# A change to a kernel

A Trainium2 kernel in raw Bass. Each change is traced through the code before it is run; then its result is given, and at the end why.

## The inputs

The reference program's inputs, by name, type and shape:

~~~text
x: float32 [1, 1024, 128]
ctx_1024: float32 [1, 6404, 128]
mask_BxSxS2_bk1: bool [1, 1024, 6404]
L0_xattn_Wq: float32 [128, 128]
L0_xattn_bq: float32 [128]
L0_xattn_Wk: float32 [128, 128]
L0_xattn_bk: float32 [128]
L0_xattn_Wv: float32 [128, 128]
L0_xattn_bv: float32 [128]
L0_xattn_Wo: float32 [128, 128]
L0_xattn_bo: float32 [128]
L0_ffn_gate_w: float32 [8, 128]
L0_ffn_w1: float32 [512, 8, 128]
L0_ffn_b1: float32 [8, 512]
L0_ffn_w2: float32 [128, 8, 512]
L0_ffn_b2: float32 [8, 128]
~~~

## The kernel

This version passes the check below. Parts that the changes do not touch are left out, as marked.

~~~python
import concourse.bass as bass
from concourse import mybir
from contextlib import ExitStack
F32 = mybir.dt.float32
BF16 = mybir.dt.bfloat16
U8 = mybir.dt.uint8
U16 = mybir.dt.uint16
I32 = mybir.dt.int32
ACT = mybir.ActivationFunctionType
ALU = mybir.AluOpType
AX = mybir.AxisListType
P = 128
S, D, H = 1024, 128, 16
HD = D // H
S2 = 6404
E, F = 8, 512
QT = S // P
FT = F // P
T = -(-S2 // P)
PAD = T * P - S2
KW = T * P
SCALE = float(HD) ** -0.5
BIG = 2.0 ** 100
# ... lines 24 to 29 stand in the diff
        def sb(name, shape, dt):
            return es.enter_context(nc.sbuf_tensor(name, shape, dt))
        def sem(name):
            return es.enter_context(nc.semaphore(name))
        kparts_dram = nc.dram_tensor("kparts_dram", (3, P, P), BF16, kind="Internal").ap()
        qparts_dram = nc.dram_tensor("qparts_dram", (3, P, S), BF16, kind="Internal").ap()
        mask_u8 = sb("mask_u8", [P, QT, KW], U8)
        ctx_sb = sb("ctx_sb", [P, T, D], F32)
        x_sb = sb("x_sb", [P, QT, D], F32)
        arenaA = sb("arenaA", [P, 4096], F32)
        arenaB = sb("arenaB", [P, 4, 1024], F32)
        qS = sb("qS", [P, H, S], BF16)
        arenaC = sb("arenaC", [P, 1664], F32)
        wT = sb("wT", [P, 4, D], F32)
# ... lines 44 to 46 left out
        w1T = sb("w1T", [P, E, FT, P], F32)
        w2T = sb("w2T", [P, E, FT, D], F32)
        brow = sb("brow", [1, 4, D], F32)
        ones = sb("ones", [P, 512], F32)
        ident = sb("ident", [P, P], F32)
        identb = sb("identb", [P, P], BF16)
        nbig = sb("nbig", [P, P], BF16)
        maskT = sb("maskT", [P, 2, S], BF16)
        stat = sb("stat", [P, 6, QT], F32)
        cbuf = sb("cbuf", [P, D], F32)
        cT = sb("cT", [P, P], F32)
        kres = sb("kres", [P, 2, P], F32)
        kparts = sb("kparts", [P, 3, P], BF16)
        knext = sb("knext", [P, H, P], BF16)
# ... lines 61 to 66 stand in the diff
        hot = sb("hot", [64, 64], F32)
        plan = sb("plan", [1, 72], I32)
        s2row = sb("s2row", [1, P], F32)
# ... lines 70 to 76 left out
        tmax = peak[:, 0:128].rearrange("p (h t) -> p h t", t=QT)
        rmax = peak[:, 768:896].rearrange("p (h t) -> p h t", t=QT)
        mres = peak[:, 128:384].rearrange("p (a k) -> p a k", a=2)
        mparts = peak[:, 384:576].bitcast(BF16).rearrange("p (c k) -> p c k", c=3)
        mpT = peak[:, 576:768].bitcast(BF16).rearrange("p (c k) -> p c k", c=3)
        xn = arenaA[:, 0:1024].rearrange("p (t d) -> p t d", d=D)
# ... lines 83 to 88 stand in the diff
        gate_raw = early[0:E, 1536:1664]
        b1_raw = early[0:E, 1664:2176]
# ... lines 91 to 97 stand in the diff
        x2 = after[:, 0:1024].rearrange("p (t d) -> p t d", d=D)
        xn2 = after[:, 1024:2048].rearrange("p (t d) -> p t d", d=D)
        x2T = after[:, 2048:3072]
        ctxq = after[:, 3072:4096].rearrange("p (t d) -> p t d", d=D)
        ctxqT = after[:, 4096:5120]
# ... lines 103 to 108 stand in the diff
        bank = es.enter_context(nc.psum_tensor("bank", [P, 8, 512], F32))
        maskT_ps = bank[:, 7, :].bitcast(BF16)
        b6 = bank[:, 6, :]
        names = ("x_in w_in row_in gate_in b1_in b2_in w1_in w2_in ctx_in ctxpad mask_in pad const ln "
                 "sqrt xnT_ps xT_sb q_ps q_sb qw qr qzero wt_ps wt_sb wtb_ps wtb_sb "
                 "and_ cs cs_ps cs_sb pl_ps pl_sb plan_ready act_ev pe_w acc0 "
# ... lines 115 to 122 stand in the diff
        def _(sp):
            sp.dma_start(x_sb[:, :, :], x.rearrange("a (p t) d -> p (a t) d", t=QT)).then_inc(s["x_in"], 16)
            for i, w in enumerate((Wq, Wk, Wv, Wo)):
# ... lines 126 to 134 stand in the diff
            sp.wait_ge(s["qzero"], 1)
            for c in range(NC):
                sp.dma_start(qS[c * HD:(c + 1) * HD, :, :],
                             qparts_dram[c // 3, :, :].rearrange("(h d) q -> d h q", d=HD)).then_inc(s["qr"], 16)
            def key_rows(i, chain, written, read, copied):
                sp.wait_ge(chain, i * 4 + 4)
                sp.dma_start(kparts_dram.rearrange("c p k -> p c k"), kparts[:, :, :]).then_inc(written, 16)
                sp.wait_ge(written, i * 16 + 16)
                sp.sem_inc(s["sp_at"], 1)
                sp.wait_ge(copied, i + 1)
                for c in range(NC):
                    sp.dma_start(knext[c * HD:(c + 1) * HD, :, :],
                                 kparts_dram[c % 3, :, :].rearrange("(h d) k -> d h k", d=HD)).then_inc(read, 16)
# ... lines 148 to 171 stand in the diff
            nc.gpsimd.memset(ident[:, :], 0.0).then_inc(s["const"], 1)
            pool.wait_ge(s["const"], 1)
            nc.gpsimd.affine_select(out=ident[:, :], in_=ident[:, :], compare_op=ALU.not_equal, fill=1.0,
                                    base=0, pattern=[[-1, P]], channel_multiplier=1).then_inc(s["const"], 1)
            nc.gpsimd.memset(ones[:, :], 1.0).then_inc(s["const"], 1)
            nc.gpsimd.memset(s2row[:, :], float(S2)).then_inc(s["const"], 1)
            pool.wait_ge(s["const"], 4)
            nc.gpsimd.tensor_copy(identb[:, :], ident[:, :]).then_inc(s["const"], 1)
            nc.gpsimd.memset(nbig[:, :], 0.0).then_inc(s["const"], 1)
            nc.gpsimd.memset(tri[:, :], 1.0).then_inc(s["const"], 1)
            pool.wait_ge(s["const"], 7)
            nc.gpsimd.affine_select(out=nbig[:, :], in_=nbig[:, :], compare_op=ALU.not_equal, fill=-BIG,
                                    base=0, pattern=[[-1, P]], channel_multiplier=1).then_inc(s["const"], 1)
            nc.gpsimd.affine_select(out=tri[:, :], in_=tri[:, :], compare_op=ALU.is_gt, fill=0.0,
                                    base=0, pattern=[[1, 64]], channel_multiplier=-1).then_inc(s["const"], 1)
            nc.gpsimd.iota(iota_s[:, :], [[1, 64]], base=0, channel_multiplier=0,
                           allow_small_or_imprecise_dtypes=True).then_inc(s["const"], 1)
            nc.gpsimd.iota(iota_p[:, :], [[0, 1]], base=0, channel_multiplier=1,
                           allow_small_or_imprecise_dtypes=True).then_inc(s["const"], 1)
            nc.gpsimd.iota(iota_e[:, :], [[0, QT], [1, E]], base=0, channel_multiplier=0,
                           allow_small_or_imprecise_dtypes=True).then_inc(s["const"], 1)
            nc.gpsimd.memset(mask_u8[:, :, 0:PAD], 1).then_inc(s["pad"], 1)
            nc.gpsimd.memset(ctx_sb[:, 0, :], 0.0).then_inc(s["ctxpad"], 1)
            pool.wait_ge(s["ctxpad"], 1)
            pool.dma_start(ctx_sb[PAD:P, 0, :], ctx_in[0, 0:P - PAD, :]).then_inc(s["ctx_in"], 16)
            nc.gpsimd.memset(qS[64:P, :, :].bitcast(F32), 0.0).then_inc(s["qzero"], 1)
# ... lines 198 to 213 stand in the diff
                pool.wait_ge(ct, i + 1)
# ... lines 215 to 226 stand in the diff
            c = [0]
            def step(ins):
                c[0] += 1
                ins.then_inc(done, 1)
                dve.wait_ge(done, c[0])
            mean, var, root, inv, t1 = (stat[:, k, :] for k in range(5))
            step(nc.vector.tensor_reduce(mean, xin, axis=AX.X, op=ALU.add))
# ... lines 234 to 245 left out
        def parts3(dve, dst, src, res, chain, base):
            nc.vector.tensor_copy(dst[0], src).then_inc(chain, 1)
            dve.wait_ge(chain, base + 1)
            nc.vector.tensor_tensor(res[0], src, dst[0], ALU.subtract).then_inc(chain, 1)
            dve.wait_ge(chain, base + 2)
            nc.vector.tensor_copy(dst[1], res[0]).then_inc(chain, 1)
            dve.wait_ge(chain, base + 3)
            nc.vector.tensor_tensor(dst[2], res[0], dst[1], ALU.subtract).then_inc(chain, 1)
        @block.vector
        def _(dve):
            dve.wait_ge(s["x_in"], 16)
            layer_norm(dve, x_sb[:, :, :], xn, sq, s["ln"], s["sqrt"])
            for k in range(2):
                dve.wait_ge(s["xnT_ps"], k + 1)
                nc.vector.tensor_copy(xT[:, 512 * k:512 * k + 512], bank[:, k, :]).then_inc(s["xT_sb"], 1)
# ... lines 261 to 276 stand in the diff
                dve.wait_ge(s["and_"], c)
                nc.vector.tensor_tensor(av[:, :, 0:w], av[:, :, 0:w], av[:, :, w:2 * w], ALU.bitwise_and).then_inc(s["and_"], 1)
                c += 1
            dve.wait_ge(s["and_"], c)
            ab = and_acc[:, :].bitcast(U8).rearrange("p (t b) -> p t b", b=P)[:, :, 0:4]
            nc.vector.tensor_reduce(cnt4[:, :], ab, axis=AX.X, op=ALU.add).then_inc(s["pl_sb"], 1)
            dve.wait_ge(s["pl_ps"], 1)
            nc.vector.tensor_scalar(tcol[0:T, 0:1], b6[0:T, 0:1], 4.0 * P - 0.5, None, ALU.is_lt).then_inc(s["pl_sb"], 1)
            dve.wait_ge(s["pl_ps"], 2)
            nc.vector.tensor_copy(tcol[0:T, 1:2], b6[0:T, 1:2]).then_inc(s["pl_sb"], 1)
            dve.wait_ge(s["pl_sb"], 3)
# ... lines 288 to 295 stand in the diff
            dve.wait_ge(s["cs_ps"], 2)
            nc.vector.tensor_copy(vsrow[:, :], b6[0:1, 256:384]).then_inc(s["cs_sb"], 1)
# ... lines 298 to 341 stand in the diff
                key_parts(i, s["ct"], s["ctsb"], s["kv"], s["kch"])
            def key_copy(i):
                dve.wait_ge(s["kr"], i * 144 + 144)
                nc.vector.tensor_copy(kcur[:, :, :], knext[:, :, :]).then_inc(s["kc"], 1)
# ... lines 346 to 348 left out
            def value_copy():
                nc.vector.tensor_copy(vcur[:, :, 0:HD], b6[:, 2 * P:3 * P].rearrange("p (h d) -> p h d", d=HD)).then_inc(s["vc"], 1)
            def add(i, k):
                dve.wait_ge(s["pv"], i * 8 + k + 3)
                dve.wait_ge(s["ac"], i * 8 + k + 2)
# ... lines 354 to 360 stand in the diff
            value_copy()
            mask_copy(0)
            with dve.Fori(0, n) as i:
                for k in range(8):
                    if k >= 1:
                        add(i, k - 1)
# ... lines 367 to 370 left out
                    if k == 6:
                        dve.wait_ge(s["qk"], i * 16 + 16)
                        key_copy(i + 1)
                add(i, 7)
                value_copy()
            dve.wait_ge(s["ac"], n * 8 + 2)
            nc.vector.memset(stat[:, 5, :], 0.0).then_inc(s["fin_x"], 1)
            for hf in range(2):
# ... lines 379 to 385 stand in the diff
                if hf:
                    dve.wait_ge(s["u_dve"], 5)
                nc.vector.tensor_scalar(flag, U[:, :, HD], 0.0, None, ALU.is_equal).then_inc(s["u_dve"], 1)
                dve.wait_ge(s["u_dve"], c0 + 1)
                nc.vector.scalar_tensor_tensor(weight, flag, float(S2), U[:, :, HD], ALU.mult, ALU.add).then_inc(s["u_dve"], 1)
                for t in range(4):
                    last = nc.vector.tensor_tensor(tmp[:, H * t:H * t + H, :], over(flag)[:, H * t:H * t + H, :],
                                                   vsumB[:, :].rearrange("p (h c) -> p h c", c=HD), ALU.mult)
                last.then_inc(s["u_dve"], 1)
                dve.wait_ge(s["u_dve"], c0 + 3)
                nc.vector.tensor_tensor(cq, tmp, U[:, :, 0:HD], ALU.add)
                nc.vector.reciprocal(inv, weight).then_inc(s["u_dve"], 1)
                dve.wait_ge(s["u_dve"], c0 + 4)
                nc.vector.tensor_tensor(cq, cq, over(inv), ALU.mult).then_inc(s["u_dve"], 1)
# ... lines 400 to 438 left out
            for k in range(2):
                dve.wait_ge(s["gT_ps"], k + 1)
                nc.vector.tensor_copy(epi_e[:, 512 * k:512 * k + 512], bank[0:E, k, :]).then_inc(s["gT_sb"], 1)
            dve.wait_ge(s["b2ps"], 1)
            nc.vector.tensor_tensor(x2, x2, bank[:, 2:4, :].rearrange("p a (t d) -> p (a t) d", d=D), ALU.add).then_inc(s["yacc"], 1)
            for e in range(E):
                for t in range(QT):
                    dve.wait_ge(s["yps"], e * QT + t + 1)
                    dve.wait_ge(s["yacc"], max(1, (e - 1) * QT + t + 2))
                    last = nc.vector.scalar_tensor_tensor(x2[:, t, :], bank[:, 6 + t % 2, 0:P], ge[9][:, t, e:e + 1], x2[:, t, :],
# ... lines 449 to 454 stand in the diff
            nc.scalar.activation(wT[:, :, :], bank[:, 4, :].rearrange("p (a b) -> p a b", a=4), ACT.Copy).then_inc(s["wt_sb"], 1)
# ... lines 456 to 465 stand in the diff
            with act.Fori(0, n) as i:
                for u in range(16):
                    act.wait_ge(s["qk"], i * 16 + u + 1)
# ... lines 469 to 476 stand in the diff
                for k in range(2 * FT):
                    c = e * 2 * FT + k
                    act.wait_ge(s["hps"], c + 1)
                    if e >= 2 and k == 0:
                        act.wait_ge(s["yps"], (e - 1) * QT)
                    nc.scalar.activation(hT[:, e % 2, k // 2, 512 * (k % 2):512 * (k % 2) + 512], bank[:, 4 + c % 2, :],
                                         ACT.Gelu_apprx_tanh, bias=b1T[:, k // 2, e:e + 1]).then_inc(s["hact"], 1)
        @block.tensor
        def _(pe):
            mm = nc.tensor.matmul
            pe.wait_ge(s["const"], 12)
# ... lines 488 to 498 left out
            for k in range(2):
                pe.wait_ge(s["xT_sb"], k + 1)
                mm(bank[:, 2 + k, :], wT[:, 0, :], xT[:, 512 * k:512 * k + 512], start=True, stop=False)
                last = mm(bank[:, 2 + k, :], brow[0:1, 0, :], ones[0:1, :], start=False, stop=True)
            last.then_inc(s["q_ps"], 1)
            pe.wait_ge(s["gate_in"], 16)
            pe.wait_ge(s["b1_in"], 16)
            last = nc.tensor.transpose(bank[:, 5, 0:E], gate_raw[:, :], ident[0:E, 0:E])
            for a in range(FT):
# ... lines 508 to 523 stand in the diff
            mm(b6[0:T, 1:2], tri[0:T, 0:T], tcol[0:T, 0:1], start=True, stop=True).then_inc(s["pl_ps"], 1)
# ... lines 525 to 530 stand in the diff
            mm(b6[0:1, 256:384], csT[:, :], wT[:, 2, :], start=True, stop=True).then_inc(s["cs_ps"], 1)
            pe.wait_ge(s["cs_sb"], 3)
            mm(b6[:, 384:512], ones[0:1, 0:P], vsrow[0:1, :], start=True, stop=False)
            mm(b6[:, 384:512], s2row[0:1, :], brow[0:1, 2, :], start=False, stop=True).then_inc(s["cs_ps"], 1)
            pe.wait_ge(s["cs_sb"], 4)
            pe.wait_ge(s["plan_ready"], 1)
            pe.wait_ge(s["pl_sb"], 5)
            n = pe.value_load(plan[0:1, 64:65], min_val=1, max_val=T)
            def project(i, cb, ct, ctsb, kv, values):
                pe.wait_ge(cb, i + 1)
                nc.tensor.transpose(b6[:, 0:P], cbuf[:, :], ident[:, :]).then_inc(ct, 1)
                pe.wait_ge(ctsb, i + 1)
                mm(b6[:, P:2 * P], wT[:, 1, :], cT[:, :], start=True, stop=False)
                last = mm(b6[:, P:2 * P], brow[0:1, 1, :], ones[0:1, 0:P], start=False, stop=True)
                if values:
                    mm(b6[:, 2 * P:3 * P], cT[:, :], wT[:, 2, :], start=True, stop=False)
# ... lines 547 to 578 stand in the diff
            def scores(i, u, ui, tile_of):
                pe.wait_ge(s["ex"], i * 16 + ui + 1)
                kk = u // 2
                for a in range(2):
# ... lines 583 to 585 left out
                    last = mm(o, kcur[:, h, :], qS[:, h, cols], start=False, stop=True)
                last.then_inc(s["qk"], 1)
            def mask_turn(i):
                pe.wait_ge(s["mb"], i + 1)
                for t in range(QT):
                    last = nc.tensor.transpose(maskT_ps[:, t * P:(t + 1) * P], mbf[:, t, :], identb[:, :])
# ... lines 592 to 598 stand in the diff
            scores(0, 1, 1, 0)
            with pe.Fori(0, n) as i:
                for k in range(8):
# ... lines 602 to 607 left out
                    pe.wait_ge(s["ac"], i * 8 + k + 1)
                    if k == 0:
                        pe.wait_ge(s["vc"], i + 1)
                    for j in range(4):
                        last = mm(bank[32 * j:32 * j + 32, 4 + k % 2, :], vcur[:, 4 * (k // 2) + j, :],
                                  arenaB[:, (2 * k + j // 2) % 4, 512 * (j % 2):512 * (j % 2) + 512], start=True, stop=True,
                                  tile_position=(0, 32 * j))
                    last.then_inc(s["pv"], 1)
                    if k == 1:
# ... lines 617 to 622 stand in the diff
                for t in range(4):
                    for gg in range(4):
                        q = (4 * hf + t) * P
                        last = nc.tensor.transpose(bank[:, 4 * hf + t, gg * P:(gg + 1) * P], accU[:, gg, q:q + P], ident[:, :])
                last.then_inc(s["u_ps"], 1)
            for t in range(QT):
                pe.wait_ge(s["u_dve"], 5 * (t // 4) + 5)
# ... lines 630 to 641 stand in the diff
                if t % 4 == 3:
                    last.then_inc(s["x2T_ps"], 1)
            pe.wait_ge(s["x2T_sb"], 2)
            for t in range(QT):
                last = mm(bank[:, 2, t * E:(t + 1) * E], x2T[:, t * P:(t + 1) * P], gateT[:, :], start=True, stop=True)
            last.then_inc(s["lg"], 1)
            def up(e):
                for k in range(2 * FT):
                    c = e * 2 * FT + k
                    if c >= 2:
                        pe.wait_ge(s["hact"], c - 1)
                    mm(bank[:, 4 + c % 2, :], w1T[:, e, k // 2, :], x2T[:, 512 * (k % 2):512 * (k % 2) + 512],
                       start=True, stop=True).then_inc(s["hps"], 1)
# ... lines 655 to 696 left out
~~~

## The check

Each version is built for the chip and then run in the instruction-level simulator with its race detector on. The run must end, and the outputs must be finite and agree with the reference within bounds. A version can fail by a data race, a semaphore race, a deadlock, NaN or inf, wrong values, a read of memory that it has not written, or a refusal by the build. The simulator fills memory that was never written with NaN and refuses most reads of bytes that still belong to an earlier tile.

## Change 1, to the kernel above

~~~diff
--- before.py
+++ after.py
@@ -24,6 +24,9 @@
 EPS = 1e-5
 GATE_STEPS = 18
 NC = 9
+CHUNKS = -(-T // 4)
+BOUND = 40.0
+CTX_CUTS = [(1, 12), (12, 24), (24, 36), (36, T)]
 SHIFT_ROW = 96
 def build(nc, x, ctx_in, mask, Wq, bq, Wk, bk, Wv, bv, Wo, bo, gate_w, w1, b1, w2, b2, out):
     with ExitStack() as es:
@@ -61,6 +64,9 @@
         vcur = sb("vcur", [P, H, 32], F32)
         cnt4 = sb("cnt4", [P, T], F32)
         tcol = sb("tcol", [64, 4], F32)
+        headsel = sb("headsel", [P, H], F32)
+        norms = sb("norms", [H, 24], F32)
+        bound = sb("bound", [1, 4], F32)
         tri = sb("tri", [64, 64], F32)
         iota_s = sb("iota_s", [64, 64], F32)
         iota_p = sb("iota_p", [64, 1], F32)
@@ -83,6 +89,7 @@
         sq = arenaA[:, 1024:2048].rearrange("p (t d) -> p t d", d=D)
         qres = [arenaA[:, 1024:2048]]
         qparts = arenaA[:, 2048:3584].bitcast(BF16).rearrange("p (c q) -> p c q", c=3)
+        ctx_cT = w2T[:, :, :, :].rearrange("p e a d -> p (e a d)")[:, 0:1024].rearrange("p (b k) -> p b k", b=2)
         early = w2T[:, :, :, :].rearrange("p e a d -> p (e a d)")
         xT = early[:, 0:1024]
         wraw = early[:, 1024:1536].rearrange("p (a d) -> p a d", a=4)
@@ -91,7 +98,7 @@
         and_acc = arenaC[:, 0:KW // 4].bitcast(I32)
         kcur = arenaC[:, 0:1024].bitcast(BF16).rearrange("p (h k) -> p h k", h=H)
         mbf = arenaC[:, 1024:1536].bitcast(BF16).rearrange("p (t k) -> p t k", t=QT)
-        w2raw = arenaA[:, :].rearrange("p (e f) -> p e f", e=E)
+        w2raw = qS[:, 0:8, :].rearrange("p h q -> p (h q)").bitcast(F32).rearrange("p (e f) -> p e f", e=E)
         accU = arenaA[:, :].rearrange("p (g q) -> p g q", g=4)
         w1raw = arenaB[:, :, :].rearrange("p a (e d) -> p a e d", e=E)
         after = ctx_sb[:, :, :].rearrange("p t d -> p (t d)")
@@ -103,6 +110,7 @@
         sq2 = after[:, 5120:6144].rearrange("p (t d) -> p t d", d=D)
         g = after[:, 5120:5888].rearrange("p (a b) -> p a b", a=12)
         epi_e = after[0:E, 3072:4096]
+        squares = early[:, 2176:3200].rearrange("p (b k) -> p b k", b=2)
         hT = mask_u8[:, :, :].rearrange("p t k -> p (t k)").bitcast(F32)[:, 0:8192].rearrange(
             "p (b t q) -> p b t q", b=2, t=FT)
         maskw = mask_u8[:, :, :].bitcast(I32)
@@ -115,8 +123,9 @@
                  "m_cb m_ct m_ctsb m_kv m_kch m_kw m_kr m_kc m_mb m_qk m_red m_max m_fin m_finT m_finsb shift "
                  "cb ct ctsb kv kch kw kr kc vc mb mt mc qk ex pv ac "
                  "u_ps u_dve cq_ps cq_sb at_ps x2s ln2 sqrt2 x2T_ps x2T_sb lg gt gtexp gT_ps gT_sb "
-                 "hps hact yps yacc b2ps moe outs kinit vinit fin_x sp_at pool_at").split()
+                 "hps hact yps yacc b2ps moe outs kinit vinit fin_x sp_at pool_at dve_at pe_at hs qn_ps qn kn_ps kn bd bd_ps bd_sqrt bd_row kones sqr cc_ps cc_sb kk_ps qk_end").split()
         s = {n: sem(n) for n in names}
+        ctx_in_s = [sem(f"ctx_in{k}") for k in range(len(CTX_CUTS))]
         mask_in = [sem(f"mask_in{t}") for t in range(QT)]
         block = es.enter_context(nc.Block())
         @block.sync
@@ -126,9 +135,9 @@
                 sp.dma_start(wraw[:, i, :], w).then_inc(s["w_in"], 16)
             for i, b in enumerate((bq, bk, bv, bo)):
                 sp.dma_start(brow[0:1, i, :], b.rearrange("(a n) -> a n", a=1)).then_inc(s["row_in"], 16)
-            m = mask.rearrange("a (p t) k -> p (a t) k", t=QT)
-            for t in range(QT):
-                sp.dma_start(mask_u8[:, t, PAD:KW], m[:, t, :]).then_inc(mask_in[t], 16)
+            c = ctx_in[0, P - PAD:S2, :].rearrange("(t p) d -> p t d", p=P)
+            for k, (t0, t1) in enumerate(CTX_CUTS):
+                sp.dma_start(ctx_sb[:, t0:t1, :], c[:, t0 - 1:t1 - 1, :]).then_inc(ctx_in_s[k], 16)
             sp.wait_ge(s["q_sb"], 4)
             sp.dma_start(qparts_dram.rearrange("c p q -> p c q"), qparts[:, :, :]).then_inc(s["qw"], 16)
             sp.wait_ge(s["qw"], 16)
@@ -148,24 +157,30 @@
             sp.wait_ge(s["plan_ready"], 1)
             n = sp.value_load(plan[0:1, 64:65], min_val=1, max_val=T)
             sp.wait_ge(s["kinit"], 1)
-            with sp.Fori(0, n + 1) as i:
-                key_rows(i, s["m_kch"], s["m_kw"], s["m_kr"], s["m_kc"])
-            sp.wait_ge(s["m_kr"], n * 144 + 144)
-            sp.sem_inc(s["sp_at"], 1)
-            for c in range(3):
-                sp.wait_ge(s["m_finsb"], 1)
-                sp.dma_start(qS[SHIFT_ROW + c:SHIFT_ROW + c + 1, :, :].rearrange("a h (t q) -> a (h t) q", q=P),
-                             mpT[:, c, :]).then_inc(s["shift"], 16)
+            general = sp.value_load(plan[0:1, 65:66], min_val=0, max_val=1)
+            with sp.If(general):
+                with sp.Fori(0, n + 1) as i:
+                    key_rows(i, s["m_kch"], s["m_kw"], s["m_kr"], s["m_kc"])
+                sp.wait_ge(s["m_kr"], n * 144 + 144)
+                sp.sem_inc(s["sp_at"], 1)
+                for c in range(3):
+                    sp.wait_ge(s["m_finsb"], 1)
+                    sp.dma_start(qS[SHIFT_ROW + 1 + c:SHIFT_ROW + 2 + c, :, :].rearrange("a h (t q) -> a (h t) q", q=P),
+                                 mpT[:, c, :]).then_inc(s["shift"], 16)
             with sp.Fori(0, n + 1) as i:
                 key_rows(i, s["kch"], s["kw"], s["kr"], s["kc"])
+            sp.wait_ge(s["ac"], n * 8 + 2)
+            sp.sem_inc(s["sp_at"], 1)
+            sp.wait_ge(s["vc"], n + 1)
+            sp.sem_inc(s["sp_at"], 1)
+            sp.wait_ge(s["qk_end"], 1)
+            sp.dma_start(w1raw, w1.rearrange("(a p) e d -> p a e d", p=P)).then_inc(s["w1_in"], 16)
+            sp.dma_start(w2raw, w2).then_inc(s["w2_in"], 16)
             sp.wait_ge(s["yacc"], E * QT + 1)
             sp.dma_start(out.rearrange("a (p t) d -> p (a t) d", t=QT), x2).then_inc(s["outs"], 16)
             sp.wait_ge(s["outs"], 16)
         @block.gpsimd
         def _(pool):
-            pool.dma_start(ctx_sb[:, 1:T, :], ctx_in[0, S2 - (T - 1) * P:S2, :].rearrange("(t p) d -> p t d", p=P)
-                           ).then_inc(s["ctx_in"], 16)
-            pool.dma_start(w1raw, w1.rearrange("(a p) e d -> p a e d", p=P)).then_inc(s["w1_in"], 16)
             pool.dma_start(gate_raw[:, :], gate_w).then_inc(s["gate_in"], 16)
             pool.dma_start(b1_raw[:, :], b1).then_inc(s["b1_in"], 16)
             pool.dma_start(b2_sb[:, :], b2).then_inc(s["b2_in"], 16)
@@ -198,16 +213,14 @@
             pool.wait_ge(s["qzero"], 1)
             nc.gpsimd.memset(knext[64:P, :, :].bitcast(F32), 0.0).then_inc(s["qzero"], 1)
             pool.wait_ge(s["qzero"], 2)
-            nc.gpsimd.memset(knext[SHIFT_ROW:SHIFT_ROW + 3, :, :], 1.0).then_inc(s["kinit"], 1)
-            pool.wait_ge(s["kinit"], 1)
+            nc.gpsimd.memset(knext[SHIFT_ROW:SHIFT_ROW + 4, :, :], 1.0).then_inc(s["kones"], 1)
+            pool.wait_ge(s["kones"], 1)
+            nc.gpsimd.memset(qS[SHIFT_ROW:SHIFT_ROW + 1, :, :], 1.0).then_inc(s["qzero"], 1)
+            pool.wait_ge(s["qzero"], 3)
             nc.gpsimd.memset(vcur[:, :, :], 0.0).then_inc(s["qzero"], 1)
-            pool.wait_ge(s["qzero"], 3)
+            pool.wait_ge(s["qzero"], 4)
             nc.gpsimd.memset(vcur[:, :, HD:HD + 1], 1.0).then_inc(s["vinit"], 1)
-            pool.wait_ge(s["wtb_sb"], 8)
-            pool.wait_ge(s["qw"], 16)
-            pool.dma_start(w2raw, w2.rearrange("d e f -> d e f")).then_inc(s["w2_in"], 16)
             pool.wait_ge(s["plan_ready"], 1)
-            pool.wait_ge(s["ctx_in"], 32)
             n = pool.value_load(plan[0:1, 64:65], min_val=1, max_val=T)
             def tile_in(i, cb, ct, mb, mask_used, per_tile):
                 tile = pool.value_load(plan[0:1, bass.ds(i, 1)], min_val=0, max_val=T - 1)
@@ -215,12 +228,14 @@
                 nc.gpsimd.tensor_copy(cbuf[:, :], ctx_sb[:, bass.ds(tile, 1), :].rearrange("p a d -> p (a d)")).then_inc(cb, 1)
                 pool.wait_ge(mask_used, i * per_tile + 1)
                 nc.gpsimd.tensor_copy(mbf[:, :, :], mask_u8[:, :, bass.ds(tile * P, P)]).then_inc(mb, 1)
-            with pool.Fori(0, n + 1) as i:
-                tile_in(i, s["m_cb"], s["m_ct"], s["m_mb"], s["m_qk"], 16)
-            pool.wait_ge(s["m_ct"], n + 2)
-            pool.sem_inc(s["pool_at"], 1)
-            pool.wait_ge(s["m_mb"], n + 1)
-            pool.sem_inc(s["pool_at"], 1)
+            general = pool.value_load(plan[0:1, 65:66], min_val=0, max_val=1)
+            with pool.If(general):
+                with pool.Fori(0, n + 1) as i:
+                    tile_in(i, s["m_cb"], s["m_ct"], s["m_mb"], s["m_qk"], 16)
+                pool.wait_ge(s["m_ct"], n + 2)
+                pool.sem_inc(s["pool_at"], 1)
+                pool.wait_ge(s["m_mb"], n + 1)
+                pool.sem_inc(s["pool_at"], 1)
             with pool.Fori(0, n + 1) as i:
                 tile_in(i, s["cb"], s["ct"], s["mb"], s["mt"], 1)
         def layer_norm(dve, xin, xout, scratch, done, sqrt_done):
@@ -261,16 +276,30 @@
             dve.wait_ge(s["q_ps"], 1)
             qp = bank[:, 2:4, :].rearrange("p a b -> p (a b)")
             parts3(dve, [qparts[:, k, :] for k in range(3)], qp, [qres[0]], s["q_sb"], 0)
+            dve.wait_ge(s["const"], 12)
+            nc.vector.tensor_reduce(headsel[:, :], ident[:, :].rearrange("p (h d) -> p h d", d=HD), axis=AX.X, op=ALU.add).then_inc(s["hs"], 1)
+            dve.wait_ge(s["qn_ps"], 1)
+            nc.vector.tensor_reduce(norms[:, 16:18], bank[0:H, 6:8, :], axis=AX.X, op=ALU.max).then_inc(s["qn"], 1)
+            def key_norms(c):
+                dve.wait_ge(s["kn_ps"], c + 1)
+                nc.vector.tensor_reduce(norms[:, c:c + 1], bank[0:H, 2 + c % 2, 0:min(512, KW - 512 * c)], axis=AX.X, op=ALU.max).then_inc(s["kn"], 1)
             dve.wait_ge(s["pad"], 1)
             dve.wait_ge(mask_in[0], 16)
             for t in range(1, QT):
                 dve.wait_ge(mask_in[t], 16)
                 if t > 1:
                     dve.wait_ge(s["and_"], t - 1)
+                for k in range(2 * t - 2, 2 * t if t < QT - 1 else CHUNKS):
+                    key_norms(k)
                 nc.vector.tensor_tensor(and_acc[:, :], maskw[:, 0, :] if t == 1 else and_acc[:, :], maskw[:, t, :],
                                         ALU.bitwise_and).then_inc(s["and_"], 1)
             c = QT - 1
             w = P // 4
+            dve.wait_ge(s["kn"], CHUNKS)
+            nc.vector.tensor_reduce(norms[:, 18:19], norms[:, 0:CHUNKS], axis=AX.X, op=ALU.max).then_inc(s["bd"], 1)
+            nc.vector.tensor_reduce(norms[:, 19:20], norms[:, 16:18], axis=AX.X, op=ALU.max).then_inc(s["bd"], 1)
+            dve.wait_ge(s["bd"], 2)
+            nc.vector.tensor_tensor(norms[:, 20:21], norms[:, 18:19], norms[:, 19:20], ALU.mult).then_inc(s["bd"], 1)
             av = and_acc[:, :].rearrange("p (t w) -> p t w", w=w)
             while w > 1:
                 w //= 2
@@ -288,8 +317,14 @@
             nc.vector.tensor_scalar(hot[0:T, :], iota_s[0:T, :], tcol[0:T, 1:2], tcol[0:T, 0:1], ALU.is_equal, ALU.mult).then_inc(s["pl_sb"], 1)
             dve.wait_ge(s["pl_ps"], 3)
             nc.vector.tensor_copy(plan[0:1, 0:64], b6[0:1, 64:128]).then_inc(s["pl_sb"], 1)
-            nc.vector.tensor_scalar(plan[0:1, 64:65], b6[0:1, 128:129], 1.0, None, ALU.max).then_inc(s["plan_ready"], 1)
-            dve.wait_ge(s["ctx_in"], 32)
+            nc.vector.tensor_scalar(plan[0:1, 64:65], b6[0:1, 128:129], 1.0, None, ALU.max).then_inc(s["pl_sb"], 1)
+            dve.wait_ge(s["bd_ps"], 1)
+            nc.vector.tensor_reduce(bound[:, 0:1], bank[0:1, 4, 0:H], axis=AX.X, op=ALU.max).then_inc(s["bd"], 1)
+            dve.wait_ge(s["bd_sqrt"], 1)
+            nc.vector.tensor_scalar(bound[:, 2:3], bound[:, 1:2], BOUND / SCALE, None, ALU.is_le).then_inc(s["bd"], 1)
+            dve.wait_ge(s["bd"], 5)
+            nc.vector.tensor_scalar(plan[0:1, 65:66], bound[:, 2:3], -1.0, 1.0, ALU.mult, ALU.add).then_inc(s["bd"], 1)
+            nc.vector.scalar_tensor_tensor(bound[:, 3:4], bound[:, 1:2], -1.0, bound[:, 2:3], ALU.mult, ALU.mult).then_inc(s["plan_ready"], 1)
             nc.vector.tensor_reduce(csum[:, :], ctx_sb[:, :, :].rearrange("p t d -> p d t"), axis=AX.X, op=ALU.add).then_inc(s["cs_sb"], 1)
             dve.wait_ge(s["cs_ps"], 1)
             nc.vector.tensor_copy(csT[:, :], b6[:, 200:201]).then_inc(s["cs_sb"], 1)
@@ -298,44 +333,51 @@
             dve.wait_ge(s["cs_ps"], 3)
             nc.vector.tensor_copy(vsumB[:, :], b6[:, 384:512]).then_inc(s["cs_sb"], 1)
             dve.wait_ge(s["plan_ready"], 1)
+            dve.wait_ge(s["bd_row"], 1)
+            dve.wait_ge(s["kones"], 1)
+            nc.vector.tensor_copy(knext[SHIFT_ROW:SHIFT_ROW + 1, :, :].rearrange("p h k -> p (h k)"), bank[SHIFT_ROW:SHIFT_ROW + 1, 7, 0:1].broadcast_to([1, H * P])).then_inc(s["kinit"], 1)
             n = dve.value_load(plan[0:1, 64:65], min_val=1, max_val=T)
-            nc.vector.memset(rmax[:, :, :], -4.0 * BIG).then_inc(s["m_max"], 1)
             def key_parts(i, ct, ctsb, kv, kch):
                 dve.wait_ge(ct, i + 2)
                 nc.vector.tensor_copy(cT[:, :], b6[:, 0:P]).then_inc(ctsb, 1)
                 dve.wait_ge(kv, i + 1)
                 parts3(dve, [kparts[:, k, :] for k in range(3)], b6[:, P:2 * P], [kres[:, 0, :]], kch, i * 4)
-            dve.sem_inc(s["m_kc"], 1)
-            dve.sem_inc(s["m_red"], 2)
-            def key_parts_max(i):
-                key_parts(i, s["m_ct"], s["m_ctsb"], s["m_kv"], s["m_kch"])
-            key_parts_max(0)
-            with dve.Fori(0, n) as i:
-                dve.wait_ge(s["m_kr"], i * 144 + 144)
-                dve.wait_ge(s["m_qk"], i * 16 + 1)
-                nc.vector.tensor_copy(kcur[:, :, :], knext[:, :, :]).then_inc(s["m_kc"], 1)
-                for u in range(16):
-                    t, hh = u // 2, u % 2
-                    dve.wait_ge(s["m_qk"], i * 16 + u + 2)
-                    if u == 0:
-                        dve.wait_ge(s["m_max"], i + 1)
-                    nc.vector.tensor_reduce(tmax[:, 8 * hh:8 * hh + 8, t], bank[:, 2 * hh:2 * hh + 2, :].rearrange("p a (h k) -> p (a h) k", k=P),
-                                            axis=AX.X, op=ALU.max).then_inc(s["m_red"], 1)
-                    if u == 3:
-                        dve.wait_ge(s["m_kw"], i * 16 + 16)
-                        key_parts_max(i + 1)
-                dve.wait_ge(s["m_red"], i * 16 + 18)
-                nc.vector.tensor_tensor(rmax[:, :, :], rmax[:, :, :], tmax[:, :, :], ALU.max).then_inc(s["m_max"], 1)
-            dve.wait_ge(s["m_max"], n + 1)
-            m2 = rmax[:, :, :].rearrange("p h t -> p (h t)")
-            nc.vector.tensor_scalar(mres[:, 0, :], m2, -BIG / 4, -1.0, ALU.max, ALU.mult).then_inc(s["m_fin"], 1)
-            dve.wait_ge(s["m_fin"], 1)
-            parts3(dve, [mparts[:, k, :] for k in range(3)], mres[:, 0, :], [mres[:, 1, :]], s["m_fin"], 1)
-            dve.wait_ge(s["m_finT"], 1)
-            nc.vector.tensor_copy(mpT[:, :, :], bank[:, 0, 0:192].bitcast(BF16).rearrange("p (c q) -> p c q", c=3)).then_inc(s["m_finsb"], 1)
-            dve.wait_ge(s["m_kr"], n * 144 + 144)
-            dve.wait_ge(s["shift"], 48)
-            dve.wait_ge(s["wtb_ps"], 16)
+            general = dve.value_load(plan[0:1, 65:66], min_val=0, max_val=1)
+            with dve.If(general):
+                nc.vector.memset(rmax[:, :, :], -4.0 * BIG).then_inc(s["m_max"], 1)
+                dve.sem_inc(s["m_kc"], 1)
+                dve.sem_inc(s["m_red"], 2)
+                def key_parts_max(i):
+                    key_parts(i, s["m_ct"], s["m_ctsb"], s["m_kv"], s["m_kch"])
+                key_parts_max(0)
+                with dve.Fori(0, n) as i:
+                    dve.wait_ge(s["m_kr"], i * 144 + 144)
+                    dve.wait_ge(s["m_qk"], i * 16 + 1)
+                    nc.vector.tensor_copy(kcur[:, :, :], knext[:, :, :]).then_inc(s["m_kc"], 1)
+                    for u in range(16):
+                        t, hh = u // 2, u % 2
+                        dve.wait_ge(s["m_qk"], i * 16 + u + 2)
+                        if u == 0:
+                            dve.wait_ge(s["m_max"], i + 1)
+                        nc.vector.tensor_reduce(tmax[:, 8 * hh:8 * hh + 8, t], bank[:, 2 * hh:2 * hh + 2, :].rearrange("p a (h k) -> p (a h) k", k=P),
+                                                axis=AX.X, op=ALU.max).then_inc(s["m_red"], 1)
+                        if u == 3:
+                            dve.wait_ge(s["m_kw"], i * 16 + 16)
+                            key_parts_max(i + 1)
+                    dve.wait_ge(s["m_red"], i * 16 + 18)
+                    nc.vector.tensor_tensor(rmax[:, :, :], rmax[:, :, :], tmax[:, :, :], ALU.max).then_inc(s["m_max"], 1)
+                dve.wait_ge(s["m_max"], n + 1)
+                m2 = rmax[:, :, :].rearrange("p h t -> p (h t)")
+                nc.vector.tensor_scalar(mres[:, 0, :], m2, -BIG / 4, -1.0, ALU.max, ALU.mult).then_inc(s["m_fin"], 1)
+                dve.wait_ge(s["m_fin"], 1)
+                parts3(dve, [mparts[:, k, :] for k in range(3)], mres[:, 0, :], [mres[:, 1, :]], s["m_fin"], 1)
+                dve.wait_ge(s["m_finT"], 1)
+                nc.vector.tensor_copy(mpT[:, :, :], bank[:, 0, 0:192].bitcast(BF16).rearrange("p (c q) -> p c q", c=3)).then_inc(s["m_finsb"], 1)
+                dve.wait_ge(s["m_kr"], n * 144 + 144)
+                dve.wait_ge(s["shift"], 48)
+                dve.wait_ge(s["m_kw"], n * 16 + 16)
+                dve.sem_inc(s["dve_at"], 1)
+            dve.wait_ge(s["qw"], 16)
             nc.vector.memset(arenaA[:, :], 0.0).then_inc(s["ac"], 1)
             dve.sem_inc(s["kc"], 1)
             def parts(i):
@@ -354,7 +396,6 @@
                 a = accU[:, k // 2, 512 * (k % 2):512 * (k % 2) + 512]
                 nc.vector.tensor_tensor(a, bank[:, 4 + k % 2, :], a, ALU.add).then_inc(s["ac"], 1)
             dve.sem_inc(s["ac"], 1)
-            dve.wait_ge(s["m_kw"], n * 16 + 16)
             parts(0)
             key_copy(0)
             dve.wait_ge(s["vinit"], 1)
@@ -379,7 +420,7 @@
                 dve.wait_ge(s["u_ps"], hf + 1)
                 U = bank[:, 4 * hf:4 * hf + 4, :].rearrange("p t (k c) -> p (t k) c", c=32)
                 c0 = 5 * hf
-                flag, weight, inv, tmp = (arenaB[:, 2 + (k == 3), 64 * (k % 3):64 * (k % 3) + (512 if k == 3 else 64)] for k in range(4))
+                flag, weight, inv, tmp = (after[:, 5120 + 64 * k:5120 + 64 * k + (512 if k == 3 else 64)] for k in range(4))
                 cq = ctxq[:, 4 * hf:4 * hf + 4, :].rearrange("p t (h c) -> p (t h) c", c=HD)
                 tmp = tmp.rearrange("p (k c) -> p k c", c=HD)
                 over = lambda a: a.rearrange("p (k a) -> p k a", a=1).broadcast_to([P, 64, HD])
@@ -449,6 +490,9 @@
                                                           ALU.mult, ALU.add).then_inc(s["yacc"], 1)
         @block.scalar
         def _(act):
+            m = mask.rearrange("a (p t) k -> p (a t) k", t=QT)
+            for t in range(QT):
+                act.dma_start(mask_u8[:, t, PAD:KW], m[:, t, :]).then_inc(mask_in[t], 16)
             act.wait_ge(s["ln"], 6)
             nc.scalar.activation(stat[:, 2, :], stat[:, 1, :], ACT.Sqrt).then_inc(s["sqrt"], 1)
             act.wait_ge(s["wt_ps"], 1)
@@ -456,10 +500,24 @@
             act.wait_ge(s["wt_ps"], 2)
             nc.scalar.activation(gateT[:, :], bank[:, 5, 0:E], ACT.Copy).then_inc(s["wt_sb"], 1)
             nc.scalar.activation(b1T[:, :, :], bank[:, 5, 64:64 + FT * E].rearrange("p (a e) -> p a e", a=FT), ACT.Copy).then_inc(s["wt_sb"], 1)
-            for k in range(16):
-                act.wait_ge(s["wtb_ps"], k + 1)
-                dst = w1T[:, k % 8, :, :] if k < 8 else w2T[:, k - 8, :, :]
-                nc.scalar.activation(dst, bank[:, 4 + k % 2, :].rearrange("p (a b) -> p a b", a=FT), ACT.Copy).then_inc(s["wtb_sb"], 1)
+            act.wait_ge(s["q_sb"], 2)
+            for k in range(2):
+                nc.scalar.activation(squares[:, k, :], bank[:, 2 + k, :], ACT.Square).then_inc(s["sqr"], 1)
+            for c in range(CHUNKS + 1):
+                if c < CHUNKS:
+                    w = min(512, KW - 512 * c)
+                    act.wait_ge(s["cc_ps"], c + 1)
+                    nc.scalar.activation(ctx_cT[:, c % 2, 0:w], bank[:, c % 2, 0:w], ACT.Copy).then_inc(s["cc_sb"], 1)
+                if c >= 1:
+                    w = min(512, KW - 512 * (c - 1))
+                    act.wait_ge(s["kk_ps"], c)
+                    if c < 3:
+                        act.wait_ge(s["qn_ps"], 1)
+                    else:
+                        act.wait_ge(s["kn_ps"], c - 2)
+                    nc.scalar.activation(squares[:, (c - 1) % 2, 0:w], bank[:, 6 + (c - 1) % 2, 0:w], ACT.Square).then_inc(s["sqr"], 1)
+            act.wait_ge(s["bd"], 4)
+            nc.scalar.activation(bound[:, 1:2], bound[:, 0:1], ACT.Sqrt, scale=1.01).then_inc(s["bd_sqrt"], 1)
             act.wait_ge(s["plan_ready"], 1)
             n = act.value_load(plan[0:1, 64:65], min_val=1, max_val=T)
             act.sem_inc(s["ex"], 2)
@@ -469,8 +527,13 @@
                     act.wait_ge(s["pv"], i * 8 + u // 2 + 1)
                     nc.scalar.activation(arenaB[:, u % 4, :], bank[:, 2 * (u % 2):2 * (u % 2) + 2, :].rearrange("p a b -> p (a b)"),
                                          ACT.Exp, scale=SCALE).then_inc(s["ex"], 1)
-            act.wait_ge(s["ln2"], 6)
-            nc.scalar.activation(stat[:, 2, :], stat[:, 1, :], ACT.Sqrt).then_inc(s["sqrt2"], 1)
+            for k in range(16):
+                act.wait_ge(s["wtb_ps"], k + 1)
+                dst = w1T[:, k % 8, :, :] if k < 8 else w2T[:, k - 8, :, :]
+                nc.scalar.activation(dst, bank[:, 6 + k % 2, :].rearrange("p (a b) -> p a b", a=FT), ACT.Copy).then_inc(s["wtb_sb"], 1)
+                if k == 7:
+                    act.wait_ge(s["ln2"], 6)
+                    nc.scalar.activation(stat[:, 2, :], stat[:, 1, :], ACT.Sqrt).then_inc(s["sqrt2"], 1)
             act.wait_ge(s["gt"], 2)
             nc.scalar.activation(g[:, 1, :], g[:, 0, :], ACT.Exp).then_inc(s["gtexp"], 1)
             for e in range(E):
@@ -508,16 +571,39 @@
                 last = nc.tensor.transpose(bank[:, 5, 64 + a * E:64 + (a + 1) * E], b1_raw[:, a * P:(a + 1) * P], ident[0:E, 0:E])
             last.then_inc(s["wt_ps"], 1)
             pe.wait_ge(s["wt_sb"], 3)
-            pe.wait_ge(s["w1_in"], 16)
-            for k in range(16):
-                if k >= 2:
-                    pe.wait_ge(s["wtb_sb"], k - 1)
-                if k == 8:
-                    pe.wait_ge(s["w2_in"], 16)
-                for a in range(FT):
-                    src = w1raw[:, a, k, :] if k < 8 else w2raw[:, k - 8, a * P:(a + 1) * P]
-                    last = nc.tensor.transpose(bank[:, 4 + k % 2, a * P:(a + 1) * P], src, ident[:, :])
-                last.then_inc(s["wtb_ps"], 1)
+            pe.wait_ge(s["hs"], 1)
+            for k in range(2):
+                pe.wait_ge(s["sqr"], k + 1)
+                last = mm(bank[0:H, 6 + k, :], headsel[:, :], squares[:, k, :], start=True, stop=True)
+            last.then_inc(s["qn_ps"], 1)
+            pe.wait_ge(s["qn"], 1)
+            pe.wait_ge(s["q_sb"], 4)
+            pe.wait_ge(s["ctx_in"], 16)
+            cuts = {t0: k for k, (t0, _) in enumerate(CTX_CUTS)}
+            for c in range(CHUNKS + 2):
+                if c < CHUNKS:
+                    tiles = range(4 * c, min(4 * c + 4, T))
+                    if c >= 2:
+                        pe.wait_ge(s["cc_sb"], c - 1)
+                    for t in tiles:
+                        if t in cuts:
+                            pe.wait_ge(ctx_in_s[cuts[t]], 16)
+                        last = nc.tensor.transpose(bank[:, c % 2, (t - 4 * c) * P:(t - 4 * c + 1) * P], ctx_sb[:, t, :], ident[:, :])
+                    last.then_inc(s["cc_ps"], 1)
+                if 1 <= c <= CHUNKS:
+                    w = min(512, KW - 512 * (c - 1))
+                    pe.wait_ge(s["cc_sb"], c)
+                    if c >= 3:
+                        pe.wait_ge(s["sqr"], c)
+                    mm(bank[:, 6 + (c - 1) % 2, 0:w], wT[:, 1, :], ctx_cT[:, (c - 1) % 2, 0:w], start=True, stop=False)
+                    mm(bank[:, 6 + (c - 1) % 2, 0:w], brow[0:1, 1, :], ones[0:1, 0:w], start=False, stop=True).then_inc(s["kk_ps"], 1)
+                if c >= 2:
+                    w = min(512, KW - 512 * (c - 2))
+                    pe.wait_ge(s["sqr"], c + 1)
+                    if c >= 4:
+                        pe.wait_ge(s["kn"], c - 3)
+                    mm(bank[0:H, 2 + (c - 2) % 2, 0:w], headsel[:, :], squares[:, (c - 2) % 2, 0:w], start=True, stop=True).then_inc(s["kn_ps"], 1)
+            pe.wait_ge(s["sqr"], CHUNKS + 2)
             pe.wait_ge(s["pl_sb"], 1)
             mm(b6[0:T, 0:1], cnt4[:, :], ones[:, 0:1], start=True, stop=True).then_inc(s["pl_ps"], 1)
             pe.wait_ge(s["pl_sb"], 2)
@@ -525,6 +611,10 @@
             pe.wait_ge(s["pl_sb"], 4)
             mm(b6[0:1, 64:128], iota_p[0:T, :], hot[0:T, :], start=True, stop=True)
             mm(b6[0:1, 128:129], tcol[0:T, 0:1], ones[0:T, 0:1], start=True, stop=True).then_inc(s["pl_ps"], 1)
+            pe.wait_ge(s["bd"], 3)
+            mm(bank[0:1, 4, 0:H], norms[:, 20:21], ident[0:H, 0:H], start=True, stop=True).then_inc(s["bd_ps"], 1)
+            pe.wait_ge(s["plan_ready"], 1)
+            mm(bank[:, 7, 0:1], ones[0:1, 0:P], bound[0:1, 3:4], start=True, stop=True).then_inc(s["bd_row"], 1)
             pe.wait_ge(s["cs_sb"], 1)
             mm(b6[:, 200:201], csum[:, :], ones[:, 0:1], start=True, stop=True).then_inc(s["cs_ps"], 1)
             pe.wait_ge(s["cs_sb"], 2)
@@ -547,32 +637,36 @@
                     last = mm(b6[:, 2 * P:3 * P], ones[0:1, 0:P], brow[0:1, 2, :], start=False, stop=True)
                 last.then_inc(kv, 1)
             pe.wait_ge(s["qr"], 16 * NC)
-            pe.wait_ge(s["qzero"], 1)
-            pe.sem_inc(s["m_ct"], 1)
-            pe.sem_inc(s["m_qk"], 1)
-            project(0, s["m_cb"], s["m_ct"], s["m_ctsb"], s["m_kv"], False)
-            with pe.Fori(0, n) as i:
-                pe.wait_ge(s["m_kc"], i + 2)
-                pe.wait_ge(s["m_mb"], i + 1)
-                for u in range(16):
-                    t, hh = u // 2, u % 2
-                    pe.wait_ge(s["m_red"], i * 16 + u + 1)
-                    for a in range(2):
-                        o = bank[:, 2 * hh + a, :]
-                        mm(o, nbig[:, :], mbf[:, t, :].rearrange("p (a k) -> p a k", a=1).broadcast_to([P, 4, P]), start=True, stop=False)
-                        for b in range(4):
-                            h = 8 * hh + 4 * a + b
-                            last = mm(o[:, b * P:(b + 1) * P], qS[:, h, t * P:(t + 1) * P], kcur[:, h, :], start=False, stop=(b == 3))
-                    last.then_inc(s["m_qk"], 1)
-                    if u == 3:
-                        pe.wait_ge(s["m_kch"], i * 4 + 4)
-                        project(i + 1, s["m_cb"], s["m_ct"], s["m_ctsb"], s["m_kv"], False)
-            pe.wait_ge(s["m_fin"], 5)
-            pt = bank[:, 0, 0:192].bitcast(BF16)
-            for c in range(3):
-                last = nc.tensor.transpose(pt[:, c * P:(c + 1) * P], mparts[:, c, :], identb[:, :])
-            last.then_inc(s["m_finT"], 1)
-            pe.wait_ge(s["m_kch"], n * 4 + 4)
+            pe.wait_ge(s["qzero"], 4)
+            general = pe.value_load(plan[0:1, 65:66], min_val=0, max_val=1)
+            with pe.If(general):
+                pe.sem_inc(s["m_ct"], 1)
+                pe.sem_inc(s["m_qk"], 1)
+                project(0, s["m_cb"], s["m_ct"], s["m_ctsb"], s["m_kv"], False)
+                with pe.Fori(0, n) as i:
+                    pe.wait_ge(s["m_kc"], i + 2)
+                    pe.wait_ge(s["m_mb"], i + 1)
+                    for u in range(16):
+                        t, hh = u // 2, u % 2
+                        pe.wait_ge(s["m_red"], i * 16 + u + 1)
+                        for a in range(2):
+                            o = bank[:, 2 * hh + a, :]
+                            mm(o, nbig[:, :], mbf[:, t, :].rearrange("p (a k) -> p a k", a=1).broadcast_to([P, 4, P]), start=True, stop=False)
+                            for b in range(4):
+                                h = 8 * hh + 4 * a + b
+                                last = mm(o[:, b * P:(b + 1) * P], qS[:, h, t * P:(t + 1) * P], kcur[:, h, :], start=False, stop=(b == 3))
+                        last.then_inc(s["m_qk"], 1)
+                        if u == 3:
+                            pe.wait_ge(s["m_kch"], i * 4 + 4)
+                            project(i + 1, s["m_cb"], s["m_ct"], s["m_ctsb"], s["m_kv"], False)
+                pe.wait_ge(s["m_fin"], 5)
+                pt = bank[:, 0, 0:192].bitcast(BF16)
+                for c in range(3):
+                    last = nc.tensor.transpose(pt[:, c * P:(c + 1) * P], mparts[:, c, :], identb[:, :])
+                last.then_inc(s["m_finT"], 1)
+                pe.wait_ge(s["m_kch"], n * 4 + 4)
+                pe.wait_ge(s["shift"], 48)
+                pe.sem_inc(s["pe_at"], 1)
             pe.sem_inc(s["ct"], 1)
             pe.sem_inc(s["pv"], 2)
             pe.sem_inc(s["mt"], 1)
@@ -592,7 +686,6 @@
                 last.then_inc(s["mt"], 1)
             project(0, s["cb"], s["ct"], s["ctsb"], s["kv"], True)
             mask_turn(0)
-            pe.wait_ge(s["shift"], 48)
             pe.wait_ge(s["kc"], 2)
             pe.wait_ge(s["mc"], 1)
             scores(0, 0, 0, 0)
@@ -617,6 +710,7 @@
                         pe.wait_ge(s["kch"], i * 4 + 4)
                         project(i + 1, s["cb"], s["ct"], s["ctsb"], s["kv"], True)
                         mask_turn(i + 1)
+            nc.tensor.matmul(b6[0:1, 508:509], ones[0:1, 0:1], ones[0:1, 0:1], start=True, stop=True).then_inc(s["qk_end"], 1)
             pe.wait_ge(s["ac"], n * 8 + 2)
             pe.wait_ge(s["vc"], n + 1)
             for hf in range(2):
@@ -630,12 +724,26 @@
                 last = nc.tensor.transpose(bank[:, t // 4, (t % 4) * P:(t % 4 + 1) * P], ctxq[:, t, :], ident[:, :])
                 if t % 4 == 3:
                     last.then_inc(s["cq_ps"], 1)
+            def expert_weights():
+                pe.wait_ge(s["w1_in"], 16)
+                for k in range(16):
+                    if k >= 2:
+                        pe.wait_ge(s["wtb_sb"], k - 1)
+                    if k == 0:
+                        pe.wait_ge(s["u_dve"], 10)
+                    if k == 8:
+                        pe.wait_ge(s["w2_in"], 16)
+                    for a in range(FT):
+                        src = w1raw[:, a, k, :] if k < 8 else w2raw[:, k - 8, a * P:(a + 1) * P]
+                        last = nc.tensor.transpose(bank[:, 6 + k % 2, a * P:(a + 1) * P], src, ident[:, :])
+                    last.then_inc(s["wtb_ps"], 1)
             for t in range(QT):
                 pe.wait_ge(s["cq_sb"], t // 4 + 1)
                 o = bank[:, 2 + t // 4, (t % 4) * P:(t % 4 + 1) * P]
                 mm(o, ctxqT[:, t * P:(t + 1) * P], wT[:, 3, :], start=True, stop=False)
                 last = mm(o, ones[0:1, 0:P], brow[0:1, 3, :], start=False, stop=True)
             last.then_inc(s["at_ps"], 1)
+            expert_weights()
             pe.wait_ge(s["ln2"], 12)
             for t in range(QT):
                 last = nc.tensor.transpose(bank[:, t // 4, (t % 4) * P:(t % 4 + 1) * P], xn2[:, t, :], ident[:, :])
~~~

### Trace

**Step 1. Hunks in order.**
- Constants: T=51, PAD=124, KW=6528, CHUNKS=13, four context cuts.
- New SBUF: `headsel`, `norms`, `bound`.
- Aliases: `ctx_cT` = early 0:1024, `squares` = early 2176:3200, `w2raw` moves from arenaA to qS heads 0-7.
- New semaphores, with `ctx_in_s[4]`.
- SP: loads context, max pass under `If`, weights loaded after the main loop.
- Pool: loads removed, `kones`, row 96 of qS set to 1, `qzero` reaches 4, `If`.
- DVE: `headsel`, norms, bound, `plan[65]`, `knext` row 96, max pass under `If`, epilogue scratch moves to `after`.
- ACT: mask DMAs, squares, context copies, Sqrt, weight copies after the exp loop from banks 6/7.
- PE: norm pipeline on banks 0-3, 6, 7; bound on banks 4 and 7; `If`; `qk_end` matmul in bank 6; `expert_weights`.

**Step 2. Sizes.** Growth is 64+96+16 = 176 bytes per partition. Allocations in omitted lines prevent a total. `early` holds 4096 words; `squares` ends at 3200 and clears `b1_raw` (1664:2176). Context rows 4:6404 make 50 tiles; the cuts cover ctx tiles 1 to 50. Tile 0 comes from the pool DMA, so `ctx_in` reaches 16, the value PE awaits.

**Step 3. Query norms.** Can ACT read banks 2/3 while DVE does? `act.wait_ge(s["q_sb"], 2)` follows DVE's second and last read of `qp`. Squares go to free words. PE waits `hs` and `sqr`, writes banks 6/7, and DVE reduces after `qn_ps`. PE waits `qn` before reusing them.

**Step 4. Key norm pipeline.**
- c=0: PE transposes tiles 0-3 into bank 0; ACT copies it to `ctx_cT[0]`.
- c=1: bank 1 is filled; chunk 0 projects to bank 6 after `cc_sb` 1. ACT squares it after `kk_ps` 1 and `qn_ps` 1, giving `sqr` 3.
- c=2: PE waits `cc_sb` 1 for bank 0, `cc_sb` 2 for projection, `sqr` 3 for norms into bank 2.
- c=6: projecting chunk 5 needs chunk 3 squared, `sqr` 6, exactly the wait. Norms of chunk 4 need chunk 2 reduced, `kn` 3 = c-3.
- c=12: three tiles; w = 384 for its projection, square and reduction.
- c=14: `sqr` 15, `kn` 11.

ACT at c overwrites `ctx_cT[c%2]` after it awaited `kk_ps` c-1. It overwrites squares after `kn_ps` c-2 for the previous reader. DVE takes chunks 0-1 at t=1, then 10-11 at t=6 and 12 at t=7: thirteen. None of these waits forms a cycle.

**Step 5. Bound.** `norms[:,16:18]` is ordered before its DVE read through `qn`, PE and `kn_ps`. `bd` counts 1, 2, 3; PE waits 3, writes bank 4 (ACT finished it at `wt_sb` 1). The reduce makes `bd` 4, ACT takes Sqrt, the comparison makes 5. `plan[65]` and then `bound[3]` follow on DVE's strict FIFO queue, and `plan_ready` sits on the latter. `pl_sb` now reaches 6; PE's wait for 5 still covers `plan[0:64]`.

**Step 6. Shift row.** Does row 96 hold the right values before use? Pool orders zeroing, `kones` and qS row 96 by `qzero` 2, `kones` 1; PE waits `qzero` 4. DVE waits `kones` and `bd_row` before writing -bound. Then `kinit` releases SP's knext loads, rows 0-71. On the fast path rows 97-99 of qS are zero. Scaled exponents go no lower than about -80, so exp stays near 1e-35, finite and normal. Masked values underflow to zero as the flag test requires. The general path has `bound[3]` zero, and rows 97-99 arrive before PE's `shift` 48.

**Step 7. Removed waits.** `ctx_in` 32 disappears on DVE and Pool; DVE's thirteenth `kn_ps` comes after every PE context wait, and Pool's `plan_ready` comes after DVE. `wtb_ps` 16 before the arenaA memset goes, but `w2raw` has left arenaA; `qw` 16 protects `qparts`. `m_kw` is now inside the branch that uses it. Bank 7's read at row 96 precedes DVE's `ctsb`, which PE awaits before `mask_turn(0)`.

**Step 8. Late weights.** SP writes arenaB after `ac` n*8+2, hence after every PV read. It writes qS after `qk_end`, which follows the extra scores on PE; matmuls complete in program order. DVE scratch no longer overlaps `w1raw`: it is at `after` 5120:5824, within 6528. PE waits `u_dve` 10 before banks 6/7. ACT's `ln2` 6 needs `at_ps`, issued before `expert_weights`, so no deadlock. Later w2T and bank 6/7 use is in omitted lines; `hact` follows the copies on ACT.

**Step 9. The `qk_end` matmul.** Is bank 6 idle when it writes `b6[0:1, 508:509]`? Offset 2 makes the last PV increment leave `pv` at 8n+2. In the last trip, i=n-1, DVE runs:

`add(i, 7)` (waits `pv` 8n+2), then `value_copy()`, which reads `b6[:, 2 * P:3 * P]` and increments `vc` to n+1.

PE, after that same last PV, issues `qk_end` at once. Its waits on `ac` n*8+2 and `vc` n+1 stand after it. Its latest `vc` wait was at k==0 of the last trip, for n only. Thus `pv` releases both: DVE through add and value_copy, PE directly into the matmul. Nothing orders the matmul against the DVE read.

**Step 10. Do they touch the same memory?** The bytes differ: column 508 against 256:384. The bank is the same, and partition 0 lies in quadrant 0, which value_copy reads. The Trainium skill's PSUM page says collisions go by bank × 32-partition quadrant, disjoint columns included, and that guarding must be by bank. The order is therefore absent for the resource that matters. SP's `vc` wait does not hold PE. In time, DVE must first add 512 columns, so a real overlap is unlikely; the missing ordering exists on every schedule.

**Step 11. Weighing.** The norm pipeline, bound, branches and weight reuse close. The remaining fault is bank 6 at the main loop's end: a PE write unordered with a DVE read of one bank and quadrant. Byte-only detection, or detection of actual overlap alone, would let it by. Forecast: a PSUM bank race is reported there.

Verdict before the run: it fails with a data race (chance of passing: 48 in 100).

### Result

The version failed with a data race.

~~~text
PsumBankConflict: PSUM bank conflict (core 0): DVE READ(bank) and the earlier PE WRITE(bank) both use PSUM bank 6, partitions 0-31, and nothing orders them: the earlier instruction is PE instruction #1235 and engine DVE is only synchronized with PE instructions through #1234.
Prior Instruction I-2208 :  PE Matmult out=[dt.float32@bank_set+3580:[[4096, 1], [1, 1]]] in=[dt.float32@ones_set:[[512, 1], [1, 1]], dt.float32@ones_set:[[512, 1], [1, 1]]] start_tensor_calc=True stop_tensor_calc=True tile_size=(32, 32) tile_position=(0, 0)  update:S[qk_end]++1
Current Instruction I-765 : DVE TensorCopy out=[dt.float32@vcur_set:[[512, 128], [32, 16], [1, 8]]] in=[dt.float32@bank_set+3328:[[4096, 128], [1, 128]]]  update:S[vc]++1
~~~

## Trying a fix

Steps 9 and 10 found it. PE #1235, I-2208, is the `qk_end` matmul at bank+3580 (bank 6, column 508); I-765 is `value_copy()` reading bank+3328 (column 256). DVE knows PE only through #1234, the last PV. The write needs PE's existing `vc` wait before it.

~~~diff
--- before.py
+++ after.py
@@ -711,7 +711,7 @@
                         project(i + 1, s["cb"], s["ct"], s["ctsb"], s["kv"], True)
                         mask_turn(i + 1)
-            nc.tensor.matmul(b6[0:1, 508:509], ones[0:1, 0:1], ones[0:1, 0:1], start=True, stop=True).then_inc(s["qk_end"], 1)
             pe.wait_ge(s["ac"], n * 8 + 2)
             pe.wait_ge(s["vc"], n + 1)
+            nc.tensor.matmul(b6[0:1, 508:509], ones[0:1, 0:1], ones[0:1, 0:1], start=True, stop=True).then_inc(s["qk_end"], 1)
             for hf in range(2):
                 for t in range(4):
~~~

`vc` n+1 comes from the final `value_copy()`, so the matmul now follows DVE's last bank 6 read of the loop. It still follows every score matmul, so `qk_end` protects qS. No cycle arises: neither wait depends on SP's weight loads, and SP already awaits both counts. No count or size changes. The remaining risk is a fault in the late weight copies or the left-out epilogue, which the first error hid. Chance of passing: 82 in 100.

The patched version passed the check.

The run confirms that the moved matmul is ordered after DVE's last loop read of bank 6 and that no later fault was hidden in the simulator; the patched version was not run on a chip. The patch cures the fault with a wait PE already had. SP awaits both counts before `qk_end` in either version.

## Why change 1 failed

The rule that decides the case is in the message and in the Trainium skill's PSUM page: PSUM is guarded by bank and quadrant. Before the change PE had no write at that point, and its `vc` wait came before its next PSUM writes.

On a chip two simultaneous accesses would raise PSUM_COLLISION and could spoil the read; whether these two ever overlap is not run.

The trace in hindsight. Steps 9 and 10 decided it. Step 10 holds, and so does step 9's finding, but its words that `pv` releases PE are wrong: PE raises `pv` and waits for no count of it there, and only its program order takes it from the last PV into the matmul. Recounting `pv` 8n+2, `vc` n+1, `sqr` 15 and the thirteen chunks agrees. The result settles step 11's doubt: the checker tests for missing order by bank and quadrant, not for shared bytes or real overlap. Step 8 rested partly on left-out lines for `ln2`, `at_ps` and the later use of w2T; the patched version's pass supports it in the simulator only. The trace named no second fault, and none appeared.

To carry over. When a matmul is added only to signal completion, check its PSUM bank and quadrant against every other engine's pending reads and writes, and check whether the waits guarding that bank stand before it or after it.
